# A change to a kernel

A Trainium2 kernel in raw Bass. Each change is traced through the code before it is run; then its result is given, and at the end why.

## The inputs

The reference program's inputs, by name, type and shape:

~~~text
dense_ctx: float32 [2048, 16]
ids: int32 [2048, 32]
tbl_0: float32 [1250, 64]
tbl_1: float32 [1250, 64]
tbl_2: float32 [1250, 64]
tbl_3: float32 [1250, 64]
tbl_4: float32 [125000, 64]
tbl_5: float32 [125000, 64]
tbl_6: float32 [125000, 64]
tbl_7: float32 [1250, 64]
tbl_8: float32 [1250, 64]
tbl_9: float32 [1250, 64]
tbl_10: float32 [12500, 64]
tbl_11: float32 [1250, 64]
tbl_12: float32 [12500, 64]
tbl_13: float32 [1000, 64]
tbl_14: float32 [1000, 64]
tbl_15: float32 [1000, 64]
tbl_16: float32 [12500, 64]
tbl_17: float32 [1250, 64]
tbl_18: float32 [1250, 64]
tbl_19: float32 [1250, 64]
tbl_20: float32 [12500, 64]
tbl_21: float32 [12500, 64]
tbl_22: float32 [1250, 64]
tbl_23: float32 [1000, 64]
tbl_24: float32 [1000, 64]
tbl_25: float32 [1250, 64]
tbl_26: float32 [1000, 64]
tbl_27: float32 [1250, 64]
tbl_28: float32 [12500, 64]
tbl_29: float32 [1000, 64]
tbl_30: float32 [1000, 64]
tbl_31: float32 [1000, 64]
W_top1: float32 [512, 512]
b_top1: float32 [512]
W_top2: float32 [512, 256]
b_top2: float32 [256]
W_top3: float32 [256, 1]
L0_rec_w: float32 [496, 64, 64]
~~~

## The kernel

This version passes the check below.

~~~python
from contextlib import ExitStack
import concourse.bass as bass
import numpy as np
from concourse import mybir
FIELDS, EMBED, BATCH, DENSE = 32, 64, 2048, 16
H1, H2 = 512, 256
P = 128
TB = 512
TILES = BATCH // TB
BLOCKS = TB // P
TWINS = FIELDS // 2
SOURCES = FIELDS - 1
def pair_row(i, j):
    return i * (2 * FIELDS - i - 1) // 2 + j - i - 1
def chunk_order():
    chunks = []
    for i in range(FIELDS - 2, -1, -1):
        chunks += [("twin", i, m) for m in range(i // 2 + 1, TWINS)]
        if i % 4 == 0:
            chunks.append(("odd", i, i // 4))
    return chunks
CHUNKS = chunk_order()
STEP = 4
STEPS = len(CHUNKS) // STEP
UNITS = len(CHUNKS) // 2
SLOTS = 32 // 2
ZBANKS = 4
TWIN_CHUNKS = [c for c in CHUNKS if c[0] == "twin"]
ODD = FIELDS // 4
LAG = 2
WG = 8
WGROUPS = len(TWIN_CHUNKS) // WG
SPLITS = WGROUPS // 2
WCOLS = WG * P
MLP = H1 // P + H2 // P + 1
def chunk_pairs(chunk):
    kind, i, m = chunk
    if kind == "twin":
        return [(i, 2 * m), (i, 2 * m + 1)]
    return [(4 * m, 4 * m + 1), (4 * m + 2, 4 * m + 3)]
def z_row(c, half):
    bank, step, group = c // (STEP * SLOTS), c % (STEP * SLOTS) // STEP, c % STEP
    return bank * P + 32 * group + 2 * step + half
def dense_row(d):
    return (ZBANKS - 1) * P + 32 * (d // 4) + 28 + d % 4
GATHER_RING, MOV_RING, W_RING, RAW_RING, PROJ_RING, PROD_RING = 8, 8, 8, 2, 3, 8
KEEP_FROM = 1
EARLY_FIRST, EARLY_T = 6, 4
LATER = 1
LATER_FIRST = 2
SPLIT_LATER = 0
W_AHEAD = 3
def with_splits(events, first):
    out, due = [], []
    for ev in events:
        out.append(ev)
        if ev[0] == "T":
            due.append(("L", ev[1], (LATER_FIRST if first else LATER) if ev[1] >= (EARLY_FIRST if first else EARLY_T) else 0))
        elif ev[0] == "P":
            due.append(("V", ev[1], SPLIT_LATER if ev[1] >= 3 else 0))
        elif ev[0] in "AB":
            due = [(kind, n, later - 1) for kind, n, later in due]
        out += [(kind, n) for kind, n, later in due if later <= 0]
        due = [(kind, n, later) for kind, n, later in due if later > 0]
    return out
def tile_schedule(first):
    group_end = {}
    seen = 0
    for c, chunk in enumerate(CHUNKS):
        if chunk[0] == "twin":
            seen += 1
            if seen % WG == 0:
                group_end[seen // WG - 1] = c // STEP
    def first_step(k):
        return min(c for c, (_, i, _) in enumerate(CHUNKS) if i <= FIELDS - 1 - 2 * k) // STEP
    def arrives(k):
        return 2.9 * (k + 1) + 2.7
    if first:
        ev = [("P", 0), ("T", 0), ("P", 1), ("Q", 0), ("T", 1), ("K", 0), ("Q", 1), ("K", 1), ("P", 2), ("T", 2),
              ("Q", 2), ("K", 2)]
        keep = [3, 4, 5]
    else:
        ev = [("W", 0), ("W", 1), ("W", 2), ("T", 0), ("R", STEPS - 2), ("R", STEPS - 1),
              ("Z", ZBANKS - 1), ("T", 1), ("M", 0), ("T", 2), ("M", 1)]
    next_t, next_m, next_w, next_p, begun, clock = 3, 2, W_AHEAD, 3, None, arrives(2) + 1.5
    for t in range(STEPS):
        lowest = min(i for _, i, _ in CHUNKS[STEP * t:STEP * t + STEP])
        needed = (FIELDS - 1 - lowest) // 2
        while next_t < TWINS and (first and (next_t <= needed or clock >= arrives(next_t) and next_t <= needed + 1)
                                  or not first and t >= max(first_step(next_t) - 3, next_t - 2, 1)):
            if next_t == needed:
                clock = max(clock, arrives(next_t) + 2.2)
            ev.append(("T", next_t))
            next_t += 1
        ev.append(("A", t))
        if t >= SLOTS and (t - LAG) % SLOTS == SLOTS - 1:
            ev.append(("Z", t // SLOTS - 1))
        if next_m < MLP:
            ev.append(("M", next_m))
            next_m += 1
        ev.append(("B", t))
        clock += 1
        if not first:
            while next_w < WGROUPS and group_end[next_w - W_AHEAD] <= t:
                ev.append(("W", next_w))
                next_w += 1
        elif begun is not None:
            ev.append(("Q", begun))
            keep += [2 * begun, 2 * begun + 1]
            begun = None
        elif next_p < SPLITS and (2 * next_p < W_RING or group_end[2 * next_p + 1 - W_RING] <= t - 1
                                    and 2 * next_p + 1 - W_RING not in keep):
            ev.append(("P", next_p))
            next_p, begun = next_p + 1, next_p
        if first and keep and t >= KEEP_FROM:
            ev.append(("K", keep.pop(0)))
        if t == MLP:
            ev.append(("D",))
    return with_splits(ev, first)
CHUNK_OF_ODD = {m: c for c, (kind, _, m) in enumerate(CHUNKS) if kind == "odd"}
TWIN_INDEX = {c: n for n, c in enumerate(c for c, x in enumerate(CHUNKS) if x[0] == "twin")}
def last_unit_of_source(i):
    mine = [c for c, (kind, a, m) in enumerate(CHUNKS) if a == i or (kind == "odd" and i == 4 * m + 2)]
    return max(mine) // 2
def last_unit_of_group(g):
    return max(c for c, n in TWIN_INDEX.items() if n // WG == g) // 2
def mov_slot(i):
    return (SOURCES - 1 - i) % MOV_RING
def source_count(i):
    return SOURCES - i
def w_uses(g):
    return len(range(g % W_RING, WGROUPS, W_RING)), g // W_RING + 1
def tower_kernel(nc, ids, tables, dense, w_twin, w_odd, w1, b1, w2, b2, w3, out):
    fp32, f32r, i32 = mybir.dt.float32, mybir.dt.float32r, mybir.dt.int32
    ALU, ACT = mybir.AluOpType, mybir.ActivationFunctionType
    w_split = nc.dram_tensor("w_split", (WGROUPS, P, WCOLS), fp32, kind="Internal").ap()
    with ExitStack() as ctx:
        def sb(name, shape, dt=fp32):
            return ctx.enter_context(nc.sbuf_tensor(name, shape, dt))
        def ps(name, shape):
            return ctx.enter_context(nc.psum_tensor(name, shape, fp32))
        def sem(name):
            return ctx.enter_context(nc.semaphore(name))
        ids_sb = sb("ids_sb", [P, BLOCKS * FIELDS], i32)
        rows = sb("rows", [P, GATHER_RING, BLOCKS, P])
        vT = sb("vT", [P, TWINS, TB])
        v_odd = sb("v_odd", [P, 2, TB])
        mov = sb("mov", [P, MOV_RING, 2, TB], f32r)
        w_raw = sb("w_raw", [P, RAW_RING, WCOLS])
        w_ring = sb("w_ring", [P, W_RING, WCOLS], f32r)
        w_odd_raw = sb("w_odd_raw", [P, ODD, 2, EMBED])
        w_odd_sb = sb("w_odd_sb", [P, ODD, 3, EMBED], f32r)
        prod = sb("prod", [P, PROD_RING, 2, TB])
        sel = sb("sel", [P, SLOTS, 32])
        ident = sb("ident", [P, P])
        z_sb = sb("z_sb", [P, ZBANKS, TB])
        h1_sb = sb("h1_sb", [P, H1 // P, TB])
        h2_sb = sb("h2_sb", [P, H2 // P, TB])
        y_sb = sb("y_sb", [P, TB // 4])
        w1_sb = sb("w1_sb", [P, ZBANKS, H1])
        w2_sb = sb("w2_sb", [P, H1 // P, H2])
        w3_sb = sb("w3_sb", [P, H2 // P])
        b1_sb = sb("b1_sb", [P, H1 // P])
        b2_sb = sb("b2_sb", [P, H2 // P])
        proj = [ps(f"proj{n}", [P, 2, TB]) for n in range(PROJ_RING)]
        z_ps = ps("z_ps", [P, TB])
        desk_ps = ps("desk_ps", [P, TB])
        desks = [proj[PROJ_RING - 1][:, 0, :], proj[PROJ_RING - 1][:, 1, :]] + (MLP - 2) * [desk_ps[:, :]]
        tail_desks = [(desk_ps[:, :], proj[0][:, 0, :])[n % 2] for n in range(MLP)]
        s_passed = sem("waits_passed")
        s_ids = sem("ids_loaded")
        s_rows = [sem(f"rows_gathered{n}") for n in range(GATHER_RING)]
        s_ident = sem("ident_made")
        s_sel = sem("sel_made")
        s_par = sem("parameters_loaded")
        s_oraw = sem("w_odd_loaded")
        s_ohi = sem("w_odd_hi")
        s_olo = sem("w_odd_split")
        s_raw = [sem(f"w_raw_loaded{n}") for n in range(RAW_RING)]
        s_whi = sem("w_hi")
        s_wlo = sem("w_lo")
        s_lomoved = sem("w_lo_moved")
        s_wsp = sem("w_split_done")
        s_scr = [sem(f"w_stored{n}") for n in range(W_RING)]
        s_w = [sem(f"w_loaded{n}") for n in range(W_RING)]
        s_turn = sem("turned")
        s_vt = sem("vt_written")
        s_hi = sem("e_hi")
        s_lo = sem("e_lo")
        s_src_hi = sem("source_hi_ready")
        s_src_lo = sem("source_lo_ready")
        s_vodd = sem("v_odd_copied")
        s_proj = sem("projected")
        s_prod = sem("multiplied")
        s_red = sem("reduced")
        s_z = sem("z_copied")
        s_dense = sem("dense_loaded")
        s_tower = sem("tower_summed")
        s_act = sem("tower_activated")
        s_out = sem("out_stored")
        block = ctx.enter_context(nc.Block())
        def wait(eng, s, tile, per_tile, count):
            value = tile * per_tile + count
            if not isinstance(tile, int) or value > 0:
                eng.wait_ge(s, value)
            if not isinstance(tile, int) and eng in alone:
                eng.sem_inc(s_passed, 1)
        def own(i):
            return slice(i % 2 * EMBED, (i % 2 + 1) * EMBED)
        def other(i):
            return own(i + 1)
        def early(tile):
            return EARLY_FIRST if isinstance(tile, int) else EARLY_T
        alone = []
        def over_tiles(eng, body):
            body(0)
            with eng.Fori(1, TILES) as tile:
                body(tile)
        @block.gpsimd
        def _(pool):
            alone.append(pool)
            def make_identity():
                pool.memset(ident[:, :], 0.0).then_inc(s_ident, 1)
                pool.wait_ge(s_ident, 1)
                pool.affine_select(out=ident[:, :], in_=ident[:, :], compare_op=ALU.not_equal, fill=1.0,
                                   base=0, pattern=[[-1, P]], channel_multiplier=1).then_inc(s_ident, 1)
            def body(tile):
                for n in range(GATHER_RING):
                    wait(pool, s_rows[n], tile, 2 * 128, 0)
                pool.dma_start(ids_sb[:, :], ids[tile, :, :]).then_inc(s_ids, 16)
                if isinstance(tile, int):
                    make_identity()
                wait(pool, s_ids, tile, 16, 16)
                for k in range(TWINS):
                    wait(pool, s_turn, tile, TWINS, k - GATHER_RING + 1)
                    for blk in range(BLOCKS):
                        for half in range(2):
                            field = 2 * (TWINS - 1 - k) + half
                            at = blk * FIELDS + field
                            pool.indirect_dma_start(
                                rows[:, k % GATHER_RING, blk, half * EMBED:(half + 1) * EMBED], None,
                                tables[field],
                                bass.IndirectOffsetOnAxis(ap=ids_sb[:, at:at + 1], axis=0),
                            ).then_inc(s_rows[k % GATHER_RING], 16)
            over_tiles(pool, body)
        @block.sync
        def _(sp):
            alone.append(sp)
            def load_raw(j):
                if j >= RAW_RING:
                    sp.wait_ge(s_wsp, j - RAW_RING + 1)
                sp.dma_start(w_raw[:, j % RAW_RING, :], w_twin[2 * j:2 * j + 2, :, :]
                             .rearrange("g k c -> (g k) c")).then_inc(s_raw[j % RAW_RING], 16)
            def store_split(g):
                sp.wait_ge(s_wsp, g // 2 + 1)
                sp.dma_start(w_split[g, :, :], w_ring[:, g % W_RING, :].bitcast(fp32)).then_inc(s_scr[g % W_RING], 16)
            def weights(tile, g):
                before = g - W_RING if g >= W_RING else max(range(g % W_RING, WGROUPS, W_RING))
                wait(sp, s_proj, tile, UNITS, last_unit_of_group(before) + 1 - (UNITS if g < W_RING else 0))
                sp.wait_ge(s_scr[g % W_RING], 16 * w_uses(g)[1])
                sp.dma_start(w_ring[:, g % W_RING, :].bitcast(fp32), w_split[g, :, :]).then_inc(s_w[g % W_RING], 16)
            def dense_rows(tile):
                wait(sp, s_tower, tile, MLP, H1 // P - MLP)
                for q in range(4):
                    sp.dma_start(z_sb[32 * q + 28:32 * q + 32, ZBANKS - 1, :],
                                 dense[tile, 4 * q:4 * q + 4, :]).then_inc(s_dense, 16)
            def result(tile):
                wait(sp, s_act, tile, MLP, 1)
                sp.dma_start(out[tile - 1, :, :], y_sb[0:P:32, :]).then_inc(s_out, 16)
            def body(tile):
                first = isinstance(tile, int)
                for ev in tile_schedule(first):
                    if ev[0] == "W" and not first:
                        weights(tile, ev[1])
                    elif ev[0] == "P":
                        for j in (range(RAW_RING) if ev[1] == 0 else ()):
                            load_raw(j)
                    elif ev[0] == "K":
                        store_split(ev[1])
                    elif ev[0] == "Q" and ev[1] + RAW_RING < SPLITS:
                        load_raw(ev[1] + RAW_RING)
                    elif ev[0] == "D":
                        dense_rows(tile)
                    elif ev == ("M", MLP - 1) and not first:
                        result(tile)
            over_tiles(sp, body)
            result(TILES)
            sp.wait_ge(s_out, 16 * TILES + 16)
        @block.scalar
        def _(act):
            for half in range(2):
                act.dma_start(w_odd_raw[half * EMBED:(half + 1) * EMBED, :, :, :], w_odd).then_inc(s_oraw, 16)
            act.sem_inc(s_act, 1)
            act.sem_inc(s_out, 16)
            act.wait_ge(s_oraw, 32)
            act.wait_ge(s_ohi, 1)
            act.activation(w_odd_sb[:, :, 0:3:2, :], w_odd_raw[:, :, :, :], ACT.Copy).then_inc(s_ohi, 1)
            def load_parameters():
                act.dma_start(w1_sb[:, :, :], w1).then_inc(s_par, 16)
                act.dma_start(w2_sb[:, :, :], w2).then_inc(s_par, 16)
                act.dma_start(w3_sb[:, :], w3).then_inc(s_par, 16)
                act.dma_start(b1_sb[:, :], b1).then_inc(s_par, 16)
                act.dma_start(b2_sb[:, :], b2).then_inc(s_par, 16)
            def weights_hi(j):
                even, odd = 2 * j, 2 * j + 1
                act.wait_ge(s_raw[j % RAW_RING], 16 * (j // RAW_RING + 1))
                if even >= W_RING:
                    act.wait_ge(s_proj, last_unit_of_group(odd - W_RING) + 1)
                    for g in (even, odd):
                        act.wait_ge(s_scr[g % W_RING], 16 * (g // W_RING))
                act.activation(w_ring[:, even % W_RING, :], w_raw[:, j % RAW_RING, :], ACT.Copy).then_inc(s_whi, 1)
            def weights_placed(j):
                even, odd = 2 * j % W_RING, (2 * j + 1) % W_RING
                act.wait_ge(s_wlo, j + 1)
                act.activation(w_ring[EMBED:P, even, :], w_ring[0:EMBED, odd, :].bitcast(fp32),
                               ACT.Copy).then_inc(s_lomoved, 1)
                act.wait_ge(s_lomoved, j + 1)
                act.activation(w_ring[0:EMBED, odd, :], w_raw[EMBED:P, j % RAW_RING, :], ACT.Copy).then_inc(s_wsp, 1)
            def turned(tile, k):
                m = TWINS - 1 - k
                mine = [i for i in (2 * m + 1, 2 * m) if i < SOURCES]
                wait(act, s_turn, tile, TWINS, k + 1)
                if k == 0:
                    wait(act, s_prod, tile, UNITS, 0)
                act.activation(vT[:, m, :], desk_ps[:, :], ACT.Copy).then_inc(s_vt, 1)
                for i in mine:
                    before = i + MOV_RING
                    if before < SOURCES:
                        wait(act, s_proj, tile, UNITS, last_unit_of_source(before) + 1)
                    else:
                        before = min(x for x in range(SOURCES) if mov_slot(x) == mov_slot(i))
                        wait(act, s_proj, tile, UNITS, last_unit_of_source(before) + 1 - UNITS)
                wait(act, s_vt, tile, TWINS, k + 1)
                for i in mine:
                    last = act.activation(mov[own(i), mov_slot(i), 0, :], vT[own(i), m, :], ACT.Copy)
                last.then_inc(s_hi, 1)
                wait(act, s_hi, tile, TWINS, k + 1)
                for i in mine:
                    act.activation(mov[other(i), mov_slot(i), 0, :], mov[own(i), mov_slot(i), 0, :].bitcast(fp32),
                                   ACT.Copy).then_inc(s_src_hi, 1)
                if m % 2 == 0:
                    g = m // 2
                    if g + 2 < ODD:
                        wait(act, s_prod, tile, UNITS, CHUNK_OF_ODD[g + 2] // 2 + 1)
                    else:
                        wait(act, s_prod, tile, UNITS, CHUNK_OF_ODD[g % 2] // 2 + 1 - UNITS)
                    act.activation(v_odd[0:EMBED, g % 2, :], vT[EMBED:P, m, :], ACT.Copy)
                    act.activation(v_odd[EMBED:P, g % 2, :], vT[EMBED:P, m + 1, :], ACT.Copy).then_inc(s_vodd, 1)
                for i in mine if k >= early(tile) else ():
                    wait(act, s_lo, tile, SOURCES, source_count(i))
                    act.activation(mov[other(i), mov_slot(i), 1, :], mov[own(i), mov_slot(i), 1, :].bitcast(fp32),
                                   ACT.Copy).then_inc(s_src_lo, 1)
            def tower(tile, n, banks):
                mlp_ps = banks[n]
                wait(act, s_tower, tile, MLP, n + 1 - MLP)
                if n < H1 // P:
                    act.activation(h1_sb[:, n, :], mlp_ps, ACT.Relu,
                                   bias=b1_sb[:, n:n + 1]).then_inc(s_act, 1)
                elif n < MLP - 1:
                    c = n - H1 // P
                    act.activation(h2_sb[:, c, :], mlp_ps, ACT.Relu,
                                   bias=b2_sb[:, c:c + 1]).then_inc(s_act, 1)
                else:
                    wait(act, s_out, tile, 16, 0)
                    act.activation(y_sb[:, :], mlp_ps[:, 0:TB // 4], ACT.Copy).then_inc(s_act, 1)
            def z_copy(tile, G):
                wait(act, s_red, tile, STEPS, SLOTS * (G + 1) if G < ZBANKS - 1 else 0)
                if G < ZBANKS - 1:
                    act.activation(z_sb[:, G, :], z_ps[:, :], ACT.Copy).then_inc(s_z, 1)
                    return
                for q in range(4):
                    part = slice(32 * q, 32 * q + 28)
                    last = act.activation(z_sb[part, G, :], z_ps[part, :], ACT.Copy)
                last.then_inc(s_z, 1)
            def body(tile):
                first = isinstance(tile, int)
                for ev in tile_schedule(first):
                    if ev[0] == "P":
                        weights_hi(ev[1])
                    elif ev[0] == "Q":
                        weights_placed(ev[1])
                    elif ev[0] == "T":
                        turned(tile, ev[1])
                        if first and ev[1] == TWINS - 1:
                            load_parameters()
                    elif ev[0] == "M" and not first:
                        tower(tile, ev[1], desks)
                    elif ev[0] == "Z" and not (first and ev[1] == ZBANKS - 1):
                        z_copy(tile, ev[1])
                if first:
                    act.wait_ge(s_par, 80)
            over_tiles(act, body)
            z_copy(TILES, ZBANKS - 1)
            for n in range(MLP):
                tower(TILES, n, tail_desks)
        @block.vector
        def _(dve):
            dve.memset(w_odd_sb[:, :, :, :].bitcast(fp32), 0.0).then_inc(s_ohi, 1)
            dve.memset(sel[:, :, :], 0.0).then_inc(s_sel, 1)
            dve.wait_ge(s_sel, 1)
            flat = sel[:, :, :].rearrange("p s c -> p (s c)")
            for half in range(2):
                last = 34 * (SLOTS - 1) + half
                dve.memset(flat[half * EMBED:(half + 1) * EMBED, half:last + 1:34], 1.0).then_inc(s_sel, 1)
            dve.wait_ge(s_ohi, 2)
            dve.tensor_tensor(w_odd_sb[EMBED:P, :, 0:3:2, :], w_odd_raw[EMBED:P, :, :, :],
                              w_odd_sb[EMBED:P, :, 0:3:2, :].bitcast(fp32), ALU.subtract).then_inc(s_olo, 1)
            def weights_lo(j):
                dve.wait_ge(s_whi, j + 1)
                dve.tensor_tensor(w_ring[:, (2 * j + 1) % W_RING, :], w_raw[:, j % RAW_RING, :],
                                  w_ring[:, 2 * j % W_RING, :].bitcast(fp32), ALU.subtract).then_inc(s_wlo, 1)
            def lo(tile, k):
                m = TWINS - 1 - k
                wait(dve, s_vt, tile, TWINS, k + 1)
                wait(dve, s_hi, tile, TWINS, k + 1)
                for i in (2 * m + 1, 2 * m):
                    if i < SOURCES:
                        dve.tensor_tensor(mov[own(i), mov_slot(i), 1, :], vT[own(i), m, :],
                                          mov[own(i), mov_slot(i), 0, :].bitcast(fp32), ALU.subtract).then_inc(s_lo, 1)
                    if i < SOURCES and k < early(tile):
                        dve.tensor_tensor(mov[other(i), mov_slot(i), 1, :], vT[own(i), m, :],
                                          mov[own(i), mov_slot(i), 0, :].bitcast(fp32),
                                          ALU.subtract).then_inc(s_src_lo, 1)
            def multiply(tile, u):
                a, b = CHUNKS[2 * u], CHUNKS[2 * u + 1]
                wait(dve, s_proj, tile, UNITS, u + 1)
                before = u - PROD_RING if u >= PROD_RING else max(range(u, UNITS, PROD_RING)) - UNITS
                wait(dve, s_red, tile, STEPS, before // 2 + 1)
                if a[0] == b[0] == "twin" and a[2] < b[2]:
                    dve.tensor_tensor(prod[:, u % PROD_RING, :, :], proj[u % PROJ_RING][:, :, :],
                                      vT[:, a[2]:b[2] + 1:b[2] - a[2], :], ALU.mult).then_inc(s_prod, 1)
                    return
                for n, (kind, _, m) in enumerate((a, b)):
                    if kind == "odd":
                        wait(dve, s_vodd, tile, ODD, ODD - m)
                    target = vT[:, m, :] if kind == "twin" else v_odd[:, m % 2, :]
                    last = dve.tensor_tensor(prod[:, u % PROD_RING, n, :], proj[u % PROJ_RING][:, n, :], target, ALU.mult)
                last.then_inc(s_prod, 1)
            def body(tile):
                first = isinstance(tile, int)
                for ev in tile_schedule(first):
                    if ev[0] == "V":
                        weights_lo(ev[1])
                    elif ev[0] == "L":
                        lo(tile, ev[1])
                    elif ev[0] in "AB":
                        multiply(tile, 2 * ev[1] + (ev[0] == "B"))
            over_tiles(dve, body)
        @block.tensor
        def _(pe):
            pe.wait_ge(s_ident, 2)
            pe.wait_ge(s_sel, 3)
            pe.wait_ge(s_olo, 1)
            def turn(tile, k):
                wait(pe, s_rows[k % GATHER_RING], tile, 2 * 128, 128 * (k // GATHER_RING + 1))
                wait(pe, s_vt, tile, TWINS, k)
                for blk in range(BLOCKS):
                    last = pe.transpose(desk_ps[:, blk * P:(blk + 1) * P],
                                        rows[:, k % GATHER_RING, blk, :], ident[:, :])
                last.then_inc(s_turn, 1)
            def weights_ready(tile, g):
                if isinstance(tile, int):
                    pe.wait_ge(s_wsp, g // 2 + 1)
                else:
                    per, use = w_uses(g)
                    wait(pe, s_w[g % W_RING], tile, 16 * per, 16 * (use - per))
            def source_ready(tile, i):
                wait(pe, s_src_hi, tile, SOURCES, source_count(i))
                wait(pe, s_src_lo, tile, SOURCES, source_count(i))
            def project(tile, u):
                before = u - PROJ_RING if u >= PROJ_RING else max(range(u, UNITS, PROJ_RING)) - UNITS
                wait(pe, s_prod, tile, UNITS, before + 1)
                if u == PROJ_RING - 1 and not isinstance(tile, int):
                    wait(pe, s_act, tile, MLP, 3 - MLP)
                for n in range(2):
                    c = 2 * u + n
                    kind, i, m = CHUNKS[c]
                    if kind == "twin":
                        w = TWIN_INDEX[c]
                        if w % WG == 0:
                            weights_ready(tile, w // WG)
                        if m == i // 2 + 1:
                            source_ready(tile, i)
                        wt = w_ring[:, (w // WG) % W_RING, (w % WG) * P:(w % WG + 1) * P]
                        parts = [(wt, i)]
                    else:
                        if m == ODD - 1:
                            source_ready(tile, i + 2)
                        wo = w_odd_sb[:, m, :, :].rearrange("p a l -> p (a l)")
                        parts = [(wo[:, 0:P], i), (wo[:, EMBED:EMBED + P], i + 2)]
                    passes = [(wt, src, part) for wt, src in parts for part in range(2)]
                    for x, (wt, src, part) in enumerate(passes):
                        last = pe.matmul(proj[u % PROJ_RING][:, n, :], lhsT=wt, rhs=mov[:, mov_slot(src), part, :],
                                         start=(x == 0), stop=(x == len(passes) - 1))
                last.then_inc(s_proj, 1)
            def reduce(tile, t, ago=0):
                bank, slot = t // SLOTS, t % SLOTS
                wait(pe, s_prod, tile, UNITS, 2 * t + 2 - ago * UNITS)
                if slot == 0:
                    wait(pe, s_z, tile, ZBANKS, bank)
                for q in range(STEP):
                    last = pe.matmul(z_ps[32 * q:32 * q + 32, :], lhsT=sel[:, slot, :],
                                     rhs=prod[:, (2 * t + q // 2) % PROD_RING, q % 2, :],
                                     start=(slot == 0), stop=(slot == SLOTS - 1 or t == STEPS - 1))
                last.then_inc(s_red, 1)
            def tower(tile, n, banks):
                mlp_ps = banks[n]
                tail = banks is tail_desks
                if tail:
                    wait(pe, s_act, tile, MLP, n + (n == MLP - 1) - MLP)
                elif n == 0 or n >= 3:
                    wait(pe, s_act, tile, MLP, n + 1 - MLP)
                if n == 0:
                    pe.wait_ge(s_par, 80)
                    wait(pe, s_z, tile, ZBANKS, -1)
                if n < H1 // P:
                    for G in range(ZBANKS):
                        if n == 0 and G == ZBANKS - 1:
                            wait(pe, s_z, tile, ZBANKS, 0)
                            wait(pe, s_dense, tile, 64, 0)
                        last = pe.matmul(mlp_ps, lhsT=w1_sb[:, G, n * P:(n + 1) * P], rhs=z_sb[:, G, :],
                                         start=(G == 0), stop=(G == ZBANKS - 1))
                elif n < MLP - 1:
                    c = n - H1 // P
                    for G in range(H1 // P):
                        if tail and c == 0:
                            wait(pe, s_act, tile, MLP, G + 2 - MLP)
                        last = pe.matmul(mlp_ps, lhsT=w2_sb[:, G, c * P:(c + 1) * P], rhs=h1_sb[:, G, :],
                                         start=(G == 0), stop=(G == H1 // P - 1))
                else:
                    for G in range(H2 // P):
                        for q in range(4):
                            last = pe.matmul(mlp_ps[32 * q:32 * q + 1, 0:TB // 4], lhsT=w3_sb[:, G:G + 1],
                                             rhs=h2_sb[:, G, q * TB // 4:(q + 1) * TB // 4],
                                             start=(G == 0), stop=(G == H2 // P - 1))
                last.then_inc(s_tower, 1)
            def body(tile):
                first = isinstance(tile, int)
                turns = items = 0
                for ev in tile_schedule(first):
                    if ev[0] == "T":
                        if items > 2 and not first:
                            wait(pe, s_act, tile, MLP, items + 1 - MLP)
                        turn(tile, ev[1])
                        turns += 1
                    elif ev[0] == "M" and not first:
                        if items >= 2:
                            wait(pe, s_vt, tile, TWINS, turns)
                        tower(tile, ev[1], desks)
                        items += 1
                    elif ev[0] == "A":
                        project(tile, 2 * ev[1])
                        if ev[1] > LAG and (ev[1] - LAG) % 2:
                            reduce(tile, ev[1] - LAG - 1)
                            reduce(tile, ev[1] - LAG)
                    elif ev[0] == "B":
                        project(tile, 2 * ev[1] + 1)
                    elif ev[0] == "R" and not first:
                        reduce(tile, ev[1], ago=1)
            over_tiles(pe, body)
            for t in range(STEPS - LAG, STEPS):
                reduce(TILES, t, ago=1)
            for n in range(MLP):
                tower(TILES, n, tail_desks)
def kernel(**inputs):
    import concourse.bacc as bacc
    from concourse.bass_utils import run_bass_kernel_spmd
    a = {k: np.asarray(v) for k, v in inputs.items()}
    twin_rows = np.array([[pair_row(*p) for p in chunk_pairs(c)] for c in TWIN_CHUNKS])
    odd_rows = np.array([[pair_row(*p) for p in chunk_pairs(CHUNKS[CHUNK_OF_ODD[g]])] for g in range(ODD)])
    z_rows = np.zeros(ZBANKS * P, np.int64)
    for c, chunk in enumerate(CHUNKS):
        for half, p in enumerate(chunk_pairs(chunk)):
            z_rows[z_row(c, half)] = pair_row(*p)
    for d in range(DENSE):
        z_rows[dense_row(d)] = FIELDS * (FIELDS - 1) // 2 + d
    w = a["L0_rec_w"]
    arrays = {
        "ids": a["ids"].reshape(TILES, BLOCKS, P, FIELDS).transpose(0, 2, 1, 3).reshape(TILES, P, BLOCKS * FIELDS),
        "dense": a["dense_ctx"].reshape(TILES, TB, DENSE).transpose(0, 2, 1),
        "w_twin": w[twin_rows].reshape(WGROUPS, WG, 2, EMBED, EMBED).transpose(0, 3, 1, 2, 4)
                  .reshape(WGROUPS, EMBED, WCOLS),
        "w_odd": w[odd_rows].transpose(2, 0, 1, 3),
        "w1": a["W_top1"][z_rows].reshape(ZBANKS, P, H1).transpose(1, 0, 2),
        "b1": a["b_top1"].reshape(H1 // P, P).T,
        "w2": a["W_top2"].reshape(H1 // P, P, H2).transpose(1, 0, 2),
        "b2": a["b_top2"].reshape(H2 // P, P).T,
        "w3": a["W_top3"].reshape(H2 // P, P).T,
    }
    arrays |= {f"tbl_{f}": a[f"tbl_{f}"] for f in range(FIELDS)}
    arrays = {k: np.ascontiguousarray(v) for k, v in arrays.items()}
    nc = bacc.Bacc("TRN2", target_bir_lowering=False, num_devices=1)
    ap = {k: nc.dram_tensor(k, v.shape, mybir.dt.from_np(v.dtype), kind="ExternalInput").ap()
          for k, v in arrays.items()}
    out = nc.dram_tensor("out", (TILES, 4, TB // 4), mybir.dt.float32, kind="ExternalOutput").ap()
    tower_kernel(nc, ap["ids"], [ap[f"tbl_{f}"] for f in range(FIELDS)], ap["dense"], ap["w_twin"], ap["w_odd"],
                 ap["w1"], ap["b1"], ap["w2"], ap["b2"], ap["w3"], out)
    r = run_bass_kernel_spmd(nc, [arrays], core_ids=[0])
    return r.results[0]["out"].reshape(BATCH, 1)
~~~

## The check

Each version is built for the chip and then run in the instruction-level simulator with its race detector on. The run must end, and the outputs must be finite and agree with the reference within bounds. A version can fail by a data race, a semaphore race, a deadlock, NaN or inf, wrong values, a read of memory that it has not written, or a refusal by the build. The simulator fills memory that was never written with NaN and refuses most reads of bytes that still belong to an earlier tile. The race detector takes semaphore waits and drains, with what follows from them, as order. Queue order serves between TensorE's matmuls and transposes, except in the row-tile case below; on another engine it does not order a compute instruction's write after an earlier compute instruction's read, whatever the distance. It also counts as data races, when nothing orders them, two engines on one PSUM bank and 32-partition quadrant, reads included; two matmuls from different row tiles of one tiling mode into one bank and quadrant; and two Pool instructions in which different Q7 cores both read or both write the same 16 partitions, the cores being counted from each operand's start partition. A wait on an engine's compute instruction covers its earlier compute instructions. Most reads of SBUF or PSUM bytes last written under another tensor's name are refused, padding included.

## Change 1, to the kernel above

~~~diff
--- before.py
+++ after.py
@@ -47,7 +47,7 @@
 KEEP_FROM = 1
 EARLY_FIRST, EARLY_T = 6, 4
 LATER = 1
-LATER_FIRST = 2
+LATER_FIRST = 3
 SPLIT_LATER = 0
 W_AHEAD = 3
 def with_splits(events, first):
~~~

### Trace

1. There is one hunk: `LATER_FIRST = 2` becomes 3. It is read only in `with_splits(events, first)` when `first` is true, for `T` events with k >= `EARLY_FIRST` = 6. It moves the `L` events (vector `lo`, semaphores `s_lo` and `s_src_lo`, buffer `mov[..., 1, :]`) one A/B event later in tile 0. No buffer, shape or semaphore count changes.

2. Mechanism. For `T` k the list `due` gets ("L", k, 3). Each A or B takes off one, and `L` is emitted at 0. With `T` k before A(t), the old order was T, A(t), B(t), L. The new order is T, A(t), B(t), the events that follow B(t), A(t+1), L.

3. Question: does the projection need source k before `L` k is reached? The chunk starts follow from `chunk_order`: i=19 at chunk 33, i=17 at 45, i=15 at 60, i=13 at 76, i=11 at 95. The first steps of k=6..10 are therefore 8, 11, 15, 19 and 23.

4. Clock of `tile_schedule(True)`, starting at 11.4 + 1.5 = 12.9:
 - t=0: no T; the clock goes to 13.9.
 - t=1: needed is 3, the clock is raised to 16.5, T3; then 17.5.
 - t=2: arrives(4)=17.2, T4; then 18.5.
 - t=3 and t=4: nothing, as arrives(5)=20.1; then 20.5.
 - t=5: needed is 5, the clock is raised to 22.3, T5; then 23.3.
 - t=6: arrives(6)=23.0 and needed+1 = 6, T6; then 24.3.
 - t=7: nothing. At t=8 the clock is 25.3 < arrives(7)=25.9, nothing.
 - t=9: 26.3 >= 25.9 and needed+1 = 7, T7.
 - t=12: T8. t=15: T9. t=19: T10. Later ones come at the first step of k-1, for instance T15 at 47 with its use at 54.

5. L6 now comes after A(7), used at A(8). L7 comes after A(10), used at A(11). L8 comes after A(13), used at 15. The later gaps are at least 4 steps. `source_ready` in `project` is met in time; that suspicion closes on these numbers.

6. Next question: what lies between B(t) and A(t+1)? `P`, `Q` and `K` are appended there, and `V` directly follows `P`, because `SPLIT_LATER` is 0. For `P` p >= 4 the condition is `group_end[2p-7] <= t - 1`, with group 2p-7 not in `keep`. P3 falls at t=0 and Q3 at t=1. For p=4, group 1 ends with the 16th twin; two odd chunks (2, 13) precede it, so it is chunk 17, step 4. P4 falls at t=5 and Q4 at t=6.

7. For p=5, group 3 ends with the 32nd twin. Odd chunks 2, 13 and 32 precede it, giving chunk 34, step 8. The condition 8 <= t-1 first holds at t=9. Group 3 left `keep` at t=1, and `begun` is None since t=6. So P5 falls at t=9, right after B(9).

8. The new sequence around t=9 is T7, A9, B9, P5, V5, (K), A10, L7. The old one was T7, A9, B9, L7, P5, V5.

9. Scalar side at T7. `turned(0, 7)` has 7 >= 6, so it runs `wait(act, s_lo, tile, SOURCES, source_count(i))`. For i=17 the value is 31-17 = 14. Sources 30 down to 18, which L0 to L6 handle, give only 13 increments. Number 14 comes from `lo(0, 7)` alone. Scalar therefore stops in T7 before its P5 event.

10. Vector side. After multiplies A9 and B9 it reaches V5: `weights_lo(5)` runs `dve.wait_ge(s_whi, 6)`. The sixth increment is made by scalar's `weights_hi(5)` at P5. Each of P0 to P4 gives one, so the count stands at 5. L7 lies behind V5 and A10 in the vector stream.

11. The cycle is closed: scalar T7 waits for L7, L7 follows V5 in the vector program, V5 waits for scalar P5, and P5 follows T7. No other instruction increments `s_lo` or `s_whi`. The Trainium skill describes each engine as having its own instruction stream, synchronised with others only through semaphores, and the scalar and vector queues as strict FIFO, so neither can skip past its wait.

12. Question: does anything fail earlier? At t=6 the order is T6, A6, B6, Q4, A7, L6. `Q` has no vector event. A7 projects chunks 28 to 31, twin group 3, whose split was made by Q1. V4 followed P4 at t=5, before T6. L6 is reached, and scalar then goes on to Q4. The waits on every rewritten `mov` slot are unchanged, so this reordering opens no unordered access before t=9.

13. Forecast: the certain fault is the scalar and vector cycle at step 9 of the first tile, independent of timing. The run should stop there with the tensor engine starved, before any output. The loop tiles use `LATER` and are unaffected, but scalar and vector never reach them.

Verdict before the run: it deadlocks (chance of passing: 2 in 100).

### Result

The version deadlocked.

~~~text
DeadlockException: Deadlock detected!
simulate(): machine quiescent with 43 timeline(s) still parked — deadlock:
  core 0 I-1380: parked on SemWait { wait: SyncWait { sync_type: semaphore, id: 141, ant_name: Some("e_lo"), wait_mode: sem_ge_imm, wait_value: Some(14), wait_reg: None }, receive_overhead_ns: 8 }
  core 0 I-2165: parked on SemWait { wait: SyncWait { sync_type: semaphore, id: 118, ant_name: Some("w_hi"), wait_mode: sem_ge_imm, wait_value: Some(6), wait_reg: None }, receive_overhead_ns: 7 }
  core 0 I-3694: parked on SemWait { wait: SyncWait { sync_type: semaphore, id: 143, ant_name: Some("source_lo_ready"), wait_mode: sem_ge_imm, wait_value: Some(14), wait_reg: None }, receive_overhead_ns: 29 }
[cut]
~~~

## Trying a fix

Step 9, with the vector order of steps 8 and 10, found this fault: I-1380 is parked on `e_lo` at 14, which `lo(0, 7)` supplies, and I-2165 on `w_hi` at 6, which `weights_hi(5)` supplies. The output is cut. P11 after B34, with T13 before A34, repeats the pattern. Delaying `V` keeps the later `L`.

~~~diff
--- before.py
+++ after.py
@@ -49,5 +49,5 @@
 LATER = 1
 LATER_FIRST = 3
-SPLIT_LATER = 0
+SPLIT_LATER = 1
 W_AHEAD = 3
 def with_splits(events, first):
~~~

V5 now falls due at A10 together with L7, and `due` holds L7 first, so `lo(0, 7)` frees scalar before vector waits for P5. T13 and P11 are ordered likewise at A35. The risk is that Q waits longer for its V, but each V still comes before the B that precedes its Q, and the multiply ahead of it uses groups split earlier. No count or buffer changes, so a pass is likely. Chance of passing: 93 in 100.

The patched version passed the check.

By the code, with `SPLIT_LATER` 1 the vector engine meets `L` 7 before `V` 5, and `L` 13 before `V` 11, and the pass shows that the run ends with no race or second fault; the patched version was not run on a chip. The patch cures the cycle and keeps every later `L`. It gives up the immediate `V` of splits 3 to 14, which now follow one more multiply event.

## Why change 1 failed

The deciding rule is that each engine runs its stream in order and stops at an unmet wait, as in the Trainium skill's account of strict FIFO scalar and vector queues. The counts come from the code. With `LATER_FIRST = 2`, `L` 7 came right after `B` 9, ahead of `V` 5, and `L` 13 right after `B` 34, ahead of `V` 11. A chip would hang too.

The trace in hindsight. The forecast was right, for the right cause. Steps 7 to 11 decided it.

Step 1, "semaphores `s_lo` and `s_src_lo`": for the `L` events that move, k from 6 on, `lo` increments only `s_lo`; `s_src_lo` is incremented by the scalar engine in `turned`, after its wait on `s_lo`.

Step 5, "The later gaps are at least 4 steps": measured from `L` to use, as the step does before it, `L` 9 follows `A` 16 and is used at step 19, and `L` 10 follows `A` 20 and is used at step 23, which is 3 each. Step 5 also says "`source_ready` in `project` is met in time"; the message shows it parked at 14, and steps 9 to 11 overrule it.

Step 8, "(K)": `keep` is empty from the end of t=7, so no `K` stands at t=9.

Step 12, "A7 projects chunks 28 to 31": it projects 28 and 29; B7 takes 30 and 31. Its order for t=6 also leaves out `K` 8, which follows `Q` 4 and acts only on the sync engine.

The failing run settles that nothing stopped it earlier. The trace stops at the first cycle; the same order returned at `T` 13 and `P` 11, and a repair had to cover both.

To carry over. When an event is delayed in a schedule that several in-order engines share, list which waiting events it now falls behind on its own engine, and check whether the engine that releases those waits is itself waiting, directly or through other engines, for the delayed event.
